# A change to a kernel

A Trainium2 kernel in raw Bass. Each change is traced through the code before it is run; then its result is given, and at the end why.

## The inputs

From the reference program:

~~~python
kernel_name = 'mk_adj_preln_d4_adj_r2_cc9ec0'
~~~

The reference program's inputs, by name, type and shape:

~~~text
x: float32 [16, 512, 128]
adj: float32 [16, 512, 512]
nodemask: float32 [16, 512]
L0_gnn_fc_w: float32 [128, 1024]
L0_gnn_fc_b: float32 [1024]
L0_gnn_q_w: float32 [128, 1]
L0_gnn_q_b: float32 [1]
L0_gnn_k_w: float32 [128, 1]
L0_gnn_k_b: float32 [1]
L0_gnn_fp_w: float32 [1024, 128]
L0_gnn_fp_b: float32 [128]
L1_gnn_W_w: float32 [128, 128]
L1_gnn_W_b: float32 [128]
L1_gnn_A: float32 [128, 128]
L1_gnn_gate_w: float32 [1, 256]
L1_gnn_gate_b: float32 [1]
L2_gnn_weight: float32 [5, 128, 128]
L2_gnn_w_ih: float32 [384, 128]
L2_gnn_w_hh: float32 [384, 128]
L2_gnn_b_ih: float32 [384]
L2_gnn_b_hh: float32 [384]
L3_gnn_w_se: float32 [3, 128]
L3_gnn_b_se: float32 [3]
L3_gnn_conv1_w: float32 [128, 128, 1]
L3_gnn_bn1_g: float32 [128]
L3_gnn_bn1_b: float32 [128]
L3_gnn_bn1_m: float32 [128]
L3_gnn_bn1_v: float32 [128]
L3_gnn_conv2_w: float32 [128, 128, 17]
L3_gnn_bn2_g: float32 [128]
L3_gnn_bn2_b: float32 [128]
L3_gnn_bn2_m: float32 [128]
L3_gnn_bn2_v: float32 [128]
L3_gnn_w_msg: float32 [128, 128]
L3_gnn_b_msg: float32 [128]
L3_gnn_w_ih: float32 [384, 256]
L3_gnn_b_ih: float32 [384]
L3_gnn_w_hh: float32 [384, 128]
L3_gnn_b_hh: float32 [384]
~~~

## The kernel

This version passes the check below. Parts that the changes do not touch are left out, as marked.

~~~python
import numpy as np
import concourse.bass as bass
from concourse import mybir
from contextlib import ExitStack
F32 = mybir.dt.float32
F32R = mybir.dt.float32r
ALU = mybir.AluOpType
ACT = mybir.ActivationFunctionType
GRAPHS, NODES, DIM = 16, 512, 128
P = 128
TILES = NODES // P
SLOTS = 2
ROUNDS = GRAPHS // SLOTS
HEADS = 8
LAYERS2 = 5
TAPS = 17
PAD = TAPS // 2
EPS = 1e-5
NEG0 = -1000000000.0
NEG1 = -9000000000000000.0
WIDTHS = [("WI2", LAYERS2 * 3 * DIM), ("c2", TAPS * DIM), ("M", HEADS * DIM), ("hh2", 3 * DIM), ("Ww", DIM), ("As", DIM),
          ("c1", DIM), ("msg", DIM), ("ih3c", 3 * DIM), ("ih3n", 3 * DIM), ("hh3", 3 * DIM)]
WCOL = {}
# ... lines 24 to 27 left out
WALL = _at
WFIRST = WCOL["M"]
COLS = (["fcb%d" % h for h in range(HEADS)] + ["qw", "kw", "fpb", "Wb", "gateb", "qb", "kb",
# ... lines 31 to 33 left out
CI = {n: i for i, n in enumerate(COLS)}
DCOLS = ["rz2r", "rz2z", "hn2", "rz3r", "rz3z", "hn3", "s1", "s2", "sh1", "sh2", "gb", "bias2", "bias1", "qkw",
         "t1", "t2", "r1", "r2", "tq"]
DI = {n: i for i, n in enumerate(DCOLS)}
PER = {
# ... lines 39 to 57 left out
ALTERNATING = {"s_banked", "s_masked", "s_negmax", "s_exped", "att", "dist_banked", "dist_exped", "weights3"}
def build(nc, x, adj, adjt, nmask, c2w, wraw, prew, fcw, fpw, cols_d, rows_d, out):
    with ExitStack() as ctx:
        def sb(name, shape, dt=F32):
            return ctx.enter_context(nc.sbuf_tensor(name, shape, dt))
        def sem(name):
            return ctx.enter_context(nc.semaphore(name))
        SL = range(SLOTS)
        WH = sb("WH", [P, WALL], F32R)
        WLO = sb("WLO", [P, WALL], F32R)
        VQH = sb("VQH", [P, 2 * HEADS], F32R)
        VQL = sb("VQL", [P, 2 * HEADS], F32R)
        VQ = sb("VQ", [P, 2 * HEADS])
        CQ = sb("CQ", [P, 2 * HEADS])
# ... lines 72 to 79 left out
        adjN = [sb(f"adjN{s}", [P, TILES, NODES]) for s in SL]
        adjT = [sb(f"adjT{s}", [P, TILES, NODES]) for s in SL]
        U = [sb(f"U{s}", [P, TILES, NODES]) for s in SL]
        AN = []
        PT = []
        for s in SL:
            with nc.sbuf_tensor(f"PT{s}", [P, TILES, NODES], F32) as pt:
                PT.append(pt)
            AN.append(sb(f"AN{s}", [P, TILES, NODES], F32R))
        F = [sb(f"F{s}", [P, 8, NODES]) for s in SL]
        G = [F[s][:, :, :].rearrange("p (t a) n -> p t (a n)", a=2) for s in SL]
        HS = [sb(f"HS{s}", [P, 2, NODES], F32R) for s in SL]
        R, tiles = [], []
        for s in SL:
            with nc.sbuf_tensor(f"tiles{s}", [P, TILES, NODES], F32) as t:
                tiles.append(t)
            R.append(sb(f"R{s}", [P, TILES, NODES], F32R))
        RELU = tiles[0]
        SC = [U[0], U[1], tiles[1]]
        C1, acc, Y = [], [], []
        for s in SL:
            with nc.sbuf_tensor(f"accY{s}", [P, 2, NODES], F32) as t:
# ... lines 102 to 104 left out
        HT = [sb(f"HT{s}", [P, NODES]) for s in SL]
        hN = [sb(f"hN{s}", [P, NODES]) for s in SL]
        X = [sb(f"X{s}", [P, TILES, DIM]) for s in SL]
        xin = [sb(f"xin{s}", [P, TILES, DIM]) for s in SL]
        nm = [sb(f"nm{s}", [P, TILES]) for s in SL]
        QK = [sb(f"QK{s}", [P, TILES, 2 * HEADS]) for s in SL]
# ... lines 111 to 120 left out
        B = [ctx.enter_context(nc.psum_tensor(f"banks{s}", [P, 4, 512], F32)) for s in SL]
        S = {name: sem(name) for name in PER}
        loaded = {n: [sem(f"{n}_loaded{s}") for s in SL] for n in ("xin", "adjN", "adjT", "nmask")}
# ... lines 124 to 131 left out
        w_split = sem("w_split")
        def after(name, turn, s, k=None):
            n = PER[name]
            k = n if k is None else k
            return S[name], turn * (SLOTS * n) + (SLOTS * (k - 1) + s + 1 if name in ALTERNATING else s * n + k)
        def tile_out(turn, s, j):
            return after("pt_act", turn, s) if j == TILES - 1 else after("pt_dve", turn, s, j + 1)
        def col(name):
            return cols[:, CI[name]:CI[name] + 1]
        def dcol(name):
            return dcols[:, DI[name]:DI[name] + 1]
        def part(t):
            return slice(t * P, (t + 1) * P)
        stage = [F[s][:, :, :].rearrange("p t n -> p (t n)") for s in SL]
        HH = [HS[s][:, 0, :] for s in SL]
        HL = [HS[s][:, 1, :] for s in SL]
# ... lines 148 to 152 left out
        def _(sp):
            def load(dst, src, signal):
                sp.dma_start(dst, src).then_inc(signal, 16)
            def nodes(t, g):
                return t[bass.ds(g, 1), :, :].rearrange("g (t p) n -> p (g t) n", p=P)
# ... lines 158 to 171 left out
            def round_of(it, more):
# ... lines 173 to 178 left out
                if more:
                    for s in SL:
                        sp.wait_ge(*after("adjacency", it, s))
                        load(adjN[s][:, :, :], nodes(adj, it * SLOTS + (SLOTS + s)), loaded["adjN"][s])
                    for s in SL:
                        sp.wait_ge(*after("residual", it * 4 + 2, s))
                        load(nm[s][:, :], nmask[bass.ds(it * SLOTS + (SLOTS + s), 1), :, :].rearrange("g p t -> p (g t)"),
                             loaded["nmask"][s])
# ... lines 187 to 189 left out
                for s in SL:
                    sp.wait_ge(*after("residual", it * 4 + 3, s))
                    sp.dma_start(nodes(out, it * SLOTS + s), X[s][:, :, :]).then_inc(x_free[s], 16)
            with sp.Fori(0, ROUNDS - 1) as it:
# ... lines 194 to 198 left out
        def _(pool):
# ... lines 200 to 211 left out
            UNITS = HEADS * SLOTS
            def rstd_of(s, turn):
                pool.wait_ge(*after("variance", turn, s))
                pool.tensor_tensor(rstd[s][:, :], var[s][:, :], mhalf[:, :], ALU.pow).then_inc(S["rstd"], 1)
            for s in SL:
                rstd_of(s, 0)
            with pool.Fori(0, ROUNDS) as it:
                for s in SL:
                    pool.wait_ge(loaded["adjN"][s], it * 32 + 16)
                    pool.tensor_tensor(tick_pool[:, s:s + 1], mhalf[:, 0:1], mhalf[:, 0:1], ALU.add)
                    pool.tensor_scalar(adjN[s][:, :, :], adjN[s][:, :, :], -1.0, -NEG0, ALU.add, ALU.mult)\
                        .then_inc(S["mask0"], 1)
                def whole(s, turn):
                    pool.wait_ge(*after("h_low", it * 4 + turn + 1, s))
                    pool.tensor_tensor(HT[s][:, :], HH[s].bitcast(F32), HL[s].bitcast(F32), ALU.add).then_inc(S["h"], 1)
                def lift(u, t):
                    turn = it * HEADS + u // SLOTS
                    pool.wait_ge(*after("relu", turn, u % SLOTS, t + 1))
                    pool.tensor_tensor(SC[u % 3][:, t, :], SC[u % 3][:, t, :], RELU[:, t, :], ALU.add)\
                        .then_inc(S["lifted"], 1)
# ... lines 232 to 249 left out
                for layer in range(LAYERS2 - 1):
                    for s in SL:
                        pool.wait_ge(*after("h_new_high", it * (LAYERS2 - 1) + layer, s))
                        pool.tensor_tensor(HL[s], HT[s][:, :], HH[s].bitcast(F32), ALU.subtract)\
                            .then_inc(S["h_new_low"], 1)
                for s in SL:
                    rstd_of(s, it * 4 + 3)
                for s in SL:
                    whole(s, 2)
                for t in range(TILES):
                    for s in SL:
# ... lines 261 to 266 left out
        def _(pe):
            def mm3(dst, w, xs, start=True, stop=True):
                pe.matmul(dst, w[0], xs[0], start=start, stop=False)
                pe.matmul(dst, w[0], xs[1], start=False, stop=False)
                return pe.matmul(dst, w[1], xs[0], start=False, stop=stop)
            def W(name, j=0, n=DIM):
                a = WCOL[name] + j * DIM
                return WH[:, a:a + n], WLO[:, a:a + n]
# ... lines 275 to 292 left out
            def transpose_in(s, turn):
                pe.wait_ge(*after("normed", turn, s))
                for t in range(TILES):
                    last = pe.transpose(B[s][:, 0, part(t)], hN[s][:, part(t)], ident[:, :])
                last.then_inc(S["h_banked"], 1)
            for s in SL:
                transpose_in(s, 0)
            with pe.Fori(0, ROUNDS) as it:
                def transpose_out(s, layer, y):
                    for t in range(TILES):
                        last = pe.transpose(B[s][:, 1, part(t)], y[:, part(t)], ident[:, :])
                    last.then_inc(S["y_banked"], 1)
                def query_keys(s):
                    pe.wait_ge(*after("h_low", it * 4, s))
                    for t in range(TILES):
                        last = mm3(B[s][:, 1, 16 * t:16 * t + 16], (HH[s][:, part(t)], HL[s][:, part(t)]),
                                   (VQH[:, :], VQL[:, :]))
                    last.then_inc(S["qk_banked"], 1)
                def values(s, t):
                    for half in range(2):
                        signal = "g_dve" if half else "g_act"
                        if t >= 2:
                            pe.wait_ge(*after(signal, it, s, t - 1))
                        elif s == 1:
                            pe.wait_ge(*after(signal, it, 0, t + 3))
                        mm3(B[t % 2][:, 2 + half, :], (HH[s][:, part(t)], HL[s][:, part(t)]),
                            W("M", 4 * half, 4 * DIM)).then_inc(S["g_banked"], 1)
                def rows_of(s, bank, column):
                    for t in range(TILES):
                        last = pe.transpose(B[s][:, bank, part(t)], column(t).broadcast_to([P, P]), ident[:, :])
                    return last
                def key_rows(u):
                    h, s = u // SLOTS, u % SLOTS
                    if h == 0:
                        pe.wait_ge(*after("qk", it, s))
                    else:
                        pe.wait_ge(*after("masked", it * HEADS + h - 1, s))
                    rows_of(s, 0, lambda t: QK[s][:, t, HEADS + h:HEADS + h + 1]).then_inc(S["kb_banked"], 1)
                UNITS = HEADS * SLOTS
# ... lines 332 to 370 left out
                                last.then_inc(S["o_banked"], 1)
                for s in SL:
                    transpose_in(s, it * 4 + 1)
                for s in SL:
                    pe.wait_ge(*after("h_low", it * 4 + 1, s))
                    pe.wait_ge(*after("residual", it * 4, s))
                    mm3(B[s][:, 1, :], W("Ww"), (HH[s], HL[s])).then_inc(S["h1_banked"], 1)
                for s in SL:
                    pe.wait_ge(*after("h1_low", it, s))
# ... lines 380 to 390 left out
                            pe.wait_ge(*after("s_masked", it, s, t - 1))
                        mm3(B[s][:, t % 2, :], (R[s][:, 2, part(t)], R[s][:, 3, part(t)]),
                            (R[s][:, 0, :], R[s][:, 1, :])).then_inc(S["s_banked"], 1)
                for s in SL:
                    pe.wait_ge(*after("h1_scaled", it, s))
                    for t in range(TILES):
                        pe.wait_ge(*after("att", it, s, t + 1))
                        last = pe.matmul(B[s][:, 2, :], F[s][:, 1, part(t)], PT[s][:, t, :], start=(t == 0),
                                         stop=(t == TILES - 1))
                    last.then_inc(S["hp_banked"], 1)
                for s in SL:
                    pe.wait_ge(*after("h", it * 3, s))
                    pe.matmul(B[s][:, 3, :], col("gw1").broadcast_to([P, P]), HT[s][:, :], start=True, stop=False)
                    pe.wait_ge(*after("hp", it, s))
                    pe.matmul(B[s][:, 3, :], col("gw2").broadcast_to([P, P]), F[s][:, 2, :], start=False, stop=True)\
                        .then_inc(S["gate_banked"], 1)
                for s in SL:
                    pe.wait_ge(*after("y1", it, s))
                    transpose_out(s, 1, Y[s])
                for s in SL:
                    transpose_in(s, it * 4 + 2)
                for n in range(LAYERS2 * SLOTS + 1):
                    s, layer = n % SLOTS, n // SLOTS
                    o, before = (n - 1) % SLOTS, (n - 1) // SLOTS
                    turn = it * LAYERS2 + layer
                    h, agg, agg_o = (HH[s], HL[s]), (R[s][:, 2, :], R[s][:, 3, :]), (R[o][:, 2, :], R[o][:, 3, :])
                    if n < LAYERS2 * SLOTS:
                        if layer == 0:
                            pe.wait_ge(*after("h", it * 3 + 1, s))
                        else:
                            pe.wait_ge(*after("h_new", it * (LAYERS2 + 1) + layer - 1, s))
                        for t in range(TILES):
                            last = pe.transpose(B[s][:, 0, part(t)], HT[s][:, part(t)], ident[:, :])
# ... lines 424 to 426 left out
                    if n < LAYERS2 * SLOTS:
                        if layer == 0:
                            pe.wait_ge(*after("h_low", it * 4 + 2, s))
                        else:
                            pe.wait_ge(*after("h_new_low", it * (LAYERS2 - 1) + layer - 1, s))
                        mm3(B[s][:, 2, :], W("hh2", 0), h, stop=False)
                        pe.wait_ge(*after("rows_low", turn, s))
                        pe.wait_ge(*after("adjacency", it, s))
                        for t in range(TILES):
                            for k in range(2):
                                last = pe.matmul(B[s][:, 1, :], R[s][:, k, part(t)], AN[s][:, t, :],
                                                 start=(t == 0 and k == 0), stop=(t == TILES - 1 and k == 1))
                        last.then_inc(S["agg_banked"], 1)
                        mm3(B[s][:, 3, :], W("hh2", 2), h).then_inc(S["hn_banked"], 1)
                        mm3(B[s][:, 0, :], W("hh2", 1), h, stop=False)
                        pe.wait_ge(*after("agg_low", turn, s))
                        mm3(B[s][:, 2, :], W("WI2", 3 * layer), agg, start=False).then_inc(S["r_banked"], 1)
                        mm3(B[s][:, 1, :], W("WI2", 3 * layer + 2), agg).then_inc(S["in_banked"], 1)
                for s in SL:
                    pe.wait_ge(*after("h_new", it * (LAYERS2 + 1) + LAYERS2 - 1, s))
                    transpose_out(s, 2, HT[s])
                for s in SL:
                    transpose_in(s, it * 4 + 3)
                for s in SL:
                    pe.wait_ge(*after("h_low", it * 4 + 3, s))
                    pe.wait_ge(*after("residual", it * 4 + 2, s))
                    mm3(B[s][:, 1, :], W("c1"), (HH[s], HL[s])).then_inc(S["c1_banked"], 1)
                    for t in range(TILES):
                        mm3(B[s][:, 3, part(t)], (HH[s][:, part(t)], HL[s][:, part(t)]), W("msg"), stop=False)
                        last = pe.matmul(B[s][:, 3, part(t)], rows[0:1, 1, :], rows[0:1, 0, :], start=False, stop=True)
                    last.then_inc(S["msg_banked"], 1)
                    pe.wait_ge(*after("h", it * 3 + 2, s))
                    pe.matmul(B[s][0:5, 2, :], cols[:, CI["se0"]:CI["se0"] + 5], HT[s][:, :])\
                        .then_inc(S["s3_banked"], 1)
                for s in SL:
# ... lines 462 to 487 left out
                for s in SL:
                    if s == 1:
                        pe.wait_ge(*after("r", it * (LAYERS2 + 1) + LAYERS2, 0))
                        transpose_in(0, it * 4 + 4)
                    h, c, n = (HH[s], HL[s]), (R[s][:, 0, :], R[s][:, 1, :]), (R[s][:, 2, :], R[s][:, 3, :])
# ... lines 493 to 503 left out
                    mm3(B[s][:, 1, :], W("ih3n", 1), n, start=False).then_inc(S["z_banked"], 1)
                pe.wait_ge(*after("h_new", it * (LAYERS2 + 1) + LAYERS2, 0))
                transpose_out(0, 3, Y[0])
                pe.wait_ge(*after("r", it * (LAYERS2 + 1) + LAYERS2, 1))
                transpose_in(1, it * 4 + 4)
                pe.wait_ge(*after("h_new", it * (LAYERS2 + 1) + LAYERS2, 1))
                transpose_out(1, 3, Y[1])
        @block.scalar
        def _(act):
# ... lines 513 to 517 left out
            act.wait_ge(setup_dve, 7)
            def h_high(s, turn):
                act.wait_ge(*after("h_banked", turn, s))
                act.activation(HH[s], B[s][:, 0, :], ACT.Relu).then_inc(S["h_high"], 1)
            for s in SL:
                h_high(s, 0)
            with act.Fori(0, ROUNDS) as it:
                def g_copy(s, t):
                    act.wait_ge(*after("g_banked", it, s, 2 * t + 1))
                    act.activation(G[s][:, t, 0:4 * DIM], B[t % 2][:, 2, :], ACT.Copy).then_inc(S["g_act"], 1)
                def relu(u, t):
                    h, s = u // SLOTS, u % SLOTS
                    act.wait_ge(*after("masked", it * HEADS + h, s, t + 1))
                    if u >= 1:
                        act.wait_ge(*after("lifted", it * HEADS + (u - 1) // SLOTS, (u - 1) % SLOTS, t + 1))
                    act.activation(RELU[:, t, :], SC[u % 3][:, t, :], ACT.Relu, bias=Q99[s][:, t, h:h + 1], scale=99.0)\
                        .then_inc(S["relu"], 1)
                def softmax_exp(u, t):
                    h, s = u // SLOTS, u % SLOTS
                    turn = it * HEADS + h
                    if t == 0:
                        act.wait_ge(*after("exp_bias", turn, s))
                    act.wait_ge(*after("lifted", turn, s, t + 1))
                    act.activation(SC[u % 3][:, t, :], SC[u % 3][:, t, :], ACT.Exp, bias=nmx[s][:, t:t + 1], scale=0.01,
                                   accum_out=den[s][:, t:t + 1]).then_inc(S["exped"], 1)
                def tile_copy(u, j):
                    h, s = u // SLOTS, u % SLOTS
                    turn = it * HEADS + h
                    if h >= 1:
                        act.wait_ge(*after("o_banked", turn - 1, s))
                    act.wait_ge(*after("pt_banked", turn, s, j + 1))
                    act.activation(PT[s][:, j, :], B[j % 2][:, 1, :], ACT.Copy).then_inc(S["pt_act"], 1)
                UNITS = HEADS * SLOTS
# ... lines 551 to 576 left out
                for s in SL:
                    act.wait_ge(*after("hp_banked", it, s))
                    act.activation(F[s][:, 2, :], B[s][:, 2, :], ACT.Relu).then_inc(S["hp"], 1)
                for s in SL:
                    act.wait_ge(*after("gate_banked", it, s))
                    act.activation(F[s][:, 3, :], B[s][:, 3, :], ACT.Tanh, bias=dcol("gb"), scale=0.5)\
                        .then_inc(S["gate"], 1)
                def gate_act(s, cell, signal, bank, tile, bias, func):
                    act.wait_ge(*after(signal + "_banked", cell, s))
                    act.activation(F[s][:, tile, :], B[s][:, bank, :], func, bias=dcol(bias), scale=0.5)\
                        .then_inc(S[signal], 1)
                def cand_act(s, cell, bias):
                    act.wait_ge(*after("cand_b", cell, s))
                    act.activation(F[s][:, 4, :], F[s][:, 3, :], ACT.Tanh, bias=col(bias)).then_inc(S["cand"], 1)
                for s in SL:
                    act.wait_ge(*after("h_banked", it * 4 + 2, s))
                    act.activation(HT[s][:, :], B[s][:, 0, :], ACT.Relu).then_inc(S["h"], 1)
                    act.wait_ge(*after("h", it * 3 + 1, s))
                    act.activation(HH[s], HT[s][:, :], ACT.Copy).then_inc(S["h_high"], 1)
                for n in range(LAYERS2 * SLOTS + 1):
                    s, layer = n % SLOTS, n // SLOTS
                    o, before = (n - 1) % SLOTS, (n - 1) // SLOTS
                    turn, cell = it * LAYERS2 + layer, it * (LAYERS2 + 1) + layer
# ... lines 600 to 611 left out
                    if end and before < LAYERS2 - 1:
                        act.wait_ge(*after("h_new", cell_o, o))
                        act.activation(HH[o], HT[o][:, :], ACT.Copy).then_inc(S["h_new_high"], 1)
                    if start:
                        gate_act(s, cell, "r", 2, 0, "rz2r", ACT.Tanh)
                for s in SL:
                    h_high(s, it * 4 + 3)
                for s in SL:
                    act.wait_ge(*after("c1_banked", it, s))
                    act.activation(F[s][:, 6, :], B[s][:, 1, :], ACT.Relu, bias=dcol("sh1"), scale=dcol("s1"))\
                        .then_inc(S["c1_high"], 1)
# ... lines 623 to 656 left out
        def _(dve):
# ... lines 658 to 660 left out
            def c2(a, n=1):
                return cols[:, CI[a]:CI[a] + n]
            def d2(a, n=1):
                return dcols[:, DI[a]:DI[a] + n]
            dve.tensor_scalar(d2("t1", 2), c2("v1", 2), EPS, None, ALU.add).then_inc(setup_dve, 1)
            dve.tensor_tensor(d2("qkw"), c2("qw"), c2("kw"), ALU.add)
            for l in "23":
# ... lines 668 to 693 left out
            dve.tensor_tensor(WLO[:, 0:WFIRST], stage[0], WH[:, 0:WFIRST].bitcast(F32),
                              ALU.subtract).then_inc(w_split, 1)
            dve.wait_ge(setup_dve, 6)
            dve.tensor_tensor(d2("sh1", 2), c2("b1", 2), d2("t1", 2), ALU.subtract)
            dve.wait_ge(setup_act, 1)
            dve.tensor_tensor(VQL[:, :], VQ[:, :], VQH[:, :].bitcast(F32), ALU.subtract).then_inc(setup_dve, 1)
            dve.wait_ge(w_split, 3)
            dve.tensor_tensor(WLO[:, WFIRST:WALL], stage[1][:, 0:WALL - WFIRST],
                              WH[:, WFIRST:WALL].bitcast(F32), ALU.subtract).then_inc(w_split, 1)
            def norm_stats(s, turn, src):
                for t in range(TILES):
                    last = dve.bn_stats(bst[s][:, t, :], src[s][:, t, :])
                last.then_inc(S["stats"], 1)
                dve.wait_ge(*after("stats", turn, s))
                dve.memset(tick_dve[:, 0, s:s + 1], 0.0)
                for t in range(TILES):
                    last = dve.bn_aggr(mv[s][:, t, :], bst[s][:, t, :])
                last.then_inc(S["aggregated"], 1)
                dve.wait_ge(*after("aggregated", turn, s))
                dve.tensor_scalar(var[s][:, :], mv[s][:, :, 1], EPS, None, ALU.add).then_inc(S["variance"], 1)
            def norm_scale(s, turn, src):
                dve.wait_ge(*after("rstd", turn, s))
                for t in range(TILES):
                    last = dve.tensor_scalar(hN[s][:, part(t)], src[s][:, t, :], mv[s][:, t, 0:1], rstd[s][:, t:t + 1],
                                             ALU.subtract, ALU.mult)
                last.then_inc(S["normed"], 1)
            def h_low(s, turn):
                dve.wait_ge(*after("h_high", turn, s))
                dve.scalar_tensor_tensor(HL[s], B[s][:, 0, :], 0.0, HH[s].bitcast(F32), ALU.max, ALU.subtract)\
                    .then_inc(S["h_low"], 1)
            for s in SL:
                dve.wait_ge(loaded["xin"][s], 16)
                norm_stats(s, 0, xin)
            for s in SL:
                norm_scale(s, 0, xin)
            for s in SL:
                h_low(s, 0)
            with dve.Fori(0, ROUNDS) as it:
                def norm(layer):
                    turn = it * 4 + layer
                    for s in SL:
                        dve.wait_ge(*after("residual", turn - 1, s))
                        norm_stats(s, turn, X)
                    for s in SL:
                        norm_scale(s, turn, X)
                    for s in SL:
                        if layer == 2:
                            dve.wait_ge(*after("h_high", turn, s))
                            dve.tensor_tensor(HL[s], HT[s][:, :], HH[s].bitcast(F32), ALU.subtract).then_inc(S["h_low"], 1)
                        else:
                            h_low(s, turn)
                def add_residual(s, layer):
                    turn = it * 4 + layer
                    if layer == 0:
                        dve.wait_ge(*after("tanh0", it, s))
                        dve.wait_ge(*after("x_half", it, s))
                        last = dve.scalar_tensor_tensor(X[s][:, :, :], Y[s].rearrange("p (t n) -> p t n", t=TILES), 0.5,
                                                        X[s][:, :, :], ALU.mult, ALU.add)
                    else:
                        dve.wait_ge(*after("y_banked", it * 3 + layer - 1, s))
                    y = B[s][:, 1, :].rearrange("p (t n) -> p t n", t=TILES)
                    if layer == 2:
                        dve.wait_ge(loaded["nmask"][s], it * 16 + 16)
                        for t in range(TILES):
                            last = dve.scalar_tensor_tensor(X[s][:, t, :], y[:, t, :], nm[s][:, t:t + 1], X[s][:, t, :],
                                                            ALU.mult, ALU.add)
                    elif layer > 0:
                        last = dve.tensor_tensor(X[s][:, :, :], y, X[s][:, :, :], ALU.add)
                    last.then_inc(S["residual"], 1)
                def query_keys(s):
                    dve.wait_ge(*after("qk_banked", it, s))
                    dve.tensor_tensor(QK[s][:, :, :], B[s][:, 1, 0:64].rearrange("p (t c) -> p t c", t=TILES),
                                      CQ[:, :].unsqueeze(1).broadcast_to([P, TILES, 2 * HEADS]), ALU.add).then_inc(S["qk"], 1)
                    dve.wait_ge(*after("qk", it, s))
                    dve.tensor_scalar(Q99[s][:, :, :], QK[s][:, :, 0:HEADS], 99.0, None, ALU.mult).then_inc(S["q99"], 1)
                def g_copy(s, t):
                    dve.wait_ge(*after("g_banked", it, s, 2 * t + 2))
                    dve.tensor_copy(G[s][:, t, 4 * DIM:8 * DIM], B[t % 2][:, 3, :]).then_inc(S["g_dve"], 1)
# ... lines 772 to 784 left out
                def exp_bias(u):
                    h, s = u // SLOTS, u % SLOTS
                    turn = it * HEADS + h
                    dve.wait_ge(*after("masked", turn, s))
                    dve.scalar_tensor_tensor(kq[s][:, :], kmax[s][:, :], -1.0, QK[s][:, :, h], ALU.mult, ALU.subtract)\
                        .then_inc(S["kmax_q"], 1)
                    dve.wait_ge(*after("kmax_q", turn, s))
                    dve.scalar_tensor_tensor(kmax[s][:, :], kq[s][:, :], 0.01, kq[s][:, :], ALU.mult, ALU.min)\
                        .then_inc(S["neg_max"], 1)
                    if u >= 2:
                        dve.wait_ge(*after("exped", turn - 1, s))
                    dve.wait_ge(*after("neg_max", turn, s))
                    dve.scalar_tensor_tensor(nmx[s][:, :], QK[s][:, :, h], 0.01, kmax[s][:, :], ALU.mult, ALU.add)\
                        .then_inc(S["exp_bias"], 1)
                def denominators(u):
                    h, s = u // SLOTS, u % SLOTS
                    dve.wait_ge(*after("exped", it * HEADS + h, s))
                    dve.reciprocal(rden[s][:, :], den[s][:, :]).then_inc(S["rden"], 1)
                def tile_copy(u, j):
                    h, s = u // SLOTS, u % SLOTS
                    turn = it * HEADS + h
                    if h >= 1 and j == 0:
                        dve.wait_ge(*after("o_banked", turn - 1, s))
                    dve.wait_ge(*after("pt_banked", turn, s, j + 1))
                    dve.tensor_copy(PT[s][:, j, :], B[j % 2][:, 1, :]).then_inc(S["pt_dve"], 1)
                def add_head(u):
                    h, s = u // SLOTS, u % SLOTS
                    turn = it * HEADS + h
                    if h == 0:
                        dve.wait_ge(*after("acc_start", it, s))
                    else:
                        dve.wait_ge(*after("o_added", turn - 1, s))
                    dve.wait_ge(*after("rden", turn, s))
                    dve.wait_ge(*after("o_banked", turn, s))
                    for t in range(TILES):
                        last = dve.scalar_tensor_tensor(acc[s][:, part(t)], B[s][:, 2 + h % 2, part(t)], rden[s][:, t:t + 1],
                                                        acc[s][:, part(t)], ALU.mult, ALU.add)
                    last.then_inc(S["o_added"], 1)
                UNITS = HEADS * SLOTS
# ... lines 824 to 830 left out
                for u in range(-1, UNITS + 2):
# ... lines 832 to 841 left out
                        exp_bias(u + 1)
                    if 0 <= u - 2 < UNITS:
                        add_head(u - 2)
                    if u == 1:
                        for s in SL:
                            dve.wait_ge(x_free[s], it * 16 + 16)
                            dve.tensor_scalar(X[s][:, :, :], xin[s][:, :, :], 0.5, None, ALU.add).then_inc(S["x_half"], 1)
                for s in SL:
                    add_residual(s, 0)
                norm(1)
                for s in SL:
                    dve.wait_ge(loaded["adjT"][s], it * 16 + 16)
                    dve.tensor_scalar(U[s][:, :, :], adjT[s][:, :, :], 0.0, NEG1, ALU.is_le, ALU.mult)\
                        .then_inc(S["mask1"], 1)
# ... lines 856 to 882 left out
                    for t in range(TILES):
                        last = dve.tensor_scalar(F[s][:, 1, part(t)], B[s][:, 3, part(t)], rden[s][:, t:t + 1], None, ALU.mult)
                    last.then_inc(S["h1_scaled"], 1)
                for s in SL:
                    dve.wait_ge(*after("h", it * 3, s))
                    dve.wait_ge(*after("hp", it, s))
                    dve.tensor_tensor(F[s][:, 4, :], HT[s][:, :], F[s][:, 2, :], ALU.subtract).then_inc(S["h_less_hp"], 1)
                for s in SL:
                    dve.wait_ge(*after("gate", it, s))
                    dve.wait_ge(*after("h_less_hp", it, s))
                    dve.scalar_tensor_tensor(F[s][:, 5, :], F[s][:, 3, :], 1.0, F[s][:, 4, :], ALU.add, ALU.mult)\
                        .then_inc(S["gate_e"], 1)
                for s in SL:
                    dve.wait_ge(*after("gate_e", it, s))
                    dve.scalar_tensor_tensor(Y[s], F[s][:, 5, :], 0.5, F[s][:, 2, :], ALU.mult, ALU.add)\
                        .then_inc(S["y1"], 1)
                for s in SL:
                    add_residual(s, 1)
                def cand_a(s, cell):
                    dve.wait_ge(*after("hn", cell, s))
                    dve.wait_ge(*after("r", cell, s))
                    dve.scalar_tensor_tensor(F[s][:, 3, :], F[s][:, 0, :], 1.0, F[s][:, 2, :], ALU.add, ALU.mult)\
                        .then_inc(S["cand_a"], 1)
                def cand_b(s, cell, in_bank):
                    dve.wait_ge(*after("cand_a", cell, s))
                    dve.wait_ge(*after("in_banked", cell, s))
                    dve.tensor_tensor(F[s][:, 3, :], B[s][:, in_bank, :], F[s][:, 3, :], ALU.add).then_inc(S["cand_b"], 1)
                def cell_zh(s, cell):
                    dve.wait_ge(*after("z", cell, s))
                    dve.scalar_tensor_tensor(F[s][:, 5, :], F[s][:, 1, :], 1.0, HT[s][:, :], ALU.add, ALU.mult)\
                        .then_inc(S["zh"], 1)
                    dve.tensor_scalar(F[s][:, 6, :], F[s][:, 1, :], -0.5, 0.5, ALU.mult, ALU.add).then_inc(S["z_rest"], 1)
                def cell_end(s, cell, dst):
                    dve.wait_ge(*after("cand", cell, s))
                    dve.wait_ge(*after("z_rest", cell, s))
                    dve.tensor_tensor(F[s][:, 4, :], F[s][:, 6, :], F[s][:, 4, :], ALU.mult).then_inc(S["z_cand"], 1)
                    dve.wait_ge(*after("z_cand", cell, s))
                    dve.scalar_tensor_tensor(dst, F[s][:, 5, :], 0.5, F[s][:, 4, :], ALU.mult, ALU.add)\
                        .then_inc(S["h_new"], 1)
                for s in SL:
                    dve.wait_ge(loaded["adjN"][s], it * 32 + 32)
                    dve.wait_ge(*after("hp_banked", it, s))
                    dve.tensor_scalar(AN[s][:, :, :], adjN[s][:, :, :], 0.0, None, ALU.not_equal)\
                        .then_inc(S["adjacency"], 1)
                norm(2)
                for n in range(LAYERS2 * SLOTS + 1):
                    s, layer = n % SLOTS, n // SLOTS
                    o, before = (n - 1) % SLOTS, (n - 1) // SLOTS
# ... lines 931 to 944 left out
                        dve.wait_ge(*after("agg_high", turn, s))
                        dve.tensor_tensor(R[s][:, 3, :], B[s][:, 1, :], R[s][:, 2, :].bitcast(F32), ALU.subtract)\
                            .then_inc(S["agg_low"], 1)
                for s in SL:
                    add_residual(s, 2)
                norm(3)
                for s in SL:
                    for edge in (0, PAD + NODES):
                        dve.memset(C1[s][:, :, edge:edge + PAD].bitcast(F32), 0.0)
                for s in SL:
                    dve.wait_ge(*after("c1_high", it, s))
                    dve.tensor_tensor(C1[s][:, 1, PAD:PAD + NODES], F[s][:, 6, :],
                                      C1[s][:, 0, PAD:PAD + NODES].bitcast(F32), ALU.subtract).then_inc(S["c1_low"], 1)
                for s in SL:
                    dve.wait_ge(loaded["xin"][s], it * 16 + 32)
                    norm_stats(s, it * 4 + 4, xin)
                for s in SL:
# ... lines 962 to 982 left out
def kernel(**inputs):
# ... lines 984 to 988 left out
    def wide(a):
        return _np.ascontiguousarray(a).reshape(P, -1)
# ... lines 991 to 998 left out
    def spread(a):
        return _np.broadcast_to(a.reshape(1, 1), (P, 1))
    def head(a):
        z = _np.zeros((P, 1), _np.float32)
        z[:a.size, 0] = a
        return z
    def gates(a):
        return wide(a.reshape(3, DIM).T)
# ... lines 1007 to 1021 left out
    for name, a in host:
        a = _np.ascontiguousarray(a)
        arrays[f"in_{name}_dram"] = a
        args.append(nc.dram_tensor(f"in_{name}_dram", a.shape, _mybir.dt.from_np(a.dtype), kind="ExternalInput").ap())
    args.append(nc.dram_tensor("out_0_dram", (GRAPHS, NODES, DIM), _mybir.dt.float32, kind="ExternalOutput").ap())
# ... lines 1027 to 1030 left out
~~~

## The check

Each version is built for the chip and then run in the instruction-level simulator with its race detector on. The run must end, and the outputs must be finite and agree with the reference within bounds. A version can fail by a data race, a semaphore race, a deadlock, NaN or inf, wrong values, a read of memory that it has not written, or a refusal by the build. The simulator fills memory that was never written with NaN and refuses most reads of bytes that still belong to an earlier tile.

## Change 1, to the kernel above

~~~diff
--- before.py
+++ after.py
@@ -371,7 +371,6 @@
                                 last.then_inc(S["o_banked"], 1)
                 for s in SL:
                     transpose_in(s, it * 4 + 1)
-                for s in SL:
                     pe.wait_ge(*after("h_low", it * 4 + 1, s))
                     pe.wait_ge(*after("residual", it * 4, s))
                     mm3(B[s][:, 1, :], W("Ww"), (HH[s], HL[s])).then_inc(S["h1_banked"], 1)
@@ -391,24 +390,28 @@
                             pe.wait_ge(*after("s_masked", it, s, t - 1))
                         mm3(B[s][:, t % 2, :], (R[s][:, 2, part(t)], R[s][:, 3, part(t)]),
                             (R[s][:, 0, :], R[s][:, 1, :])).then_inc(S["s_banked"], 1)
-                for s in SL:
+                def attend(s):
                     pe.wait_ge(*after("h1_scaled", it, s))
                     for t in range(TILES):
                         pe.wait_ge(*after("att", it, s, t + 1))
                         last = pe.matmul(B[s][:, 2, :], F[s][:, 1, part(t)], PT[s][:, t, :], start=(t == 0),
                                          stop=(t == TILES - 1))
                     last.then_inc(S["hp_banked"], 1)
-                for s in SL:
+                def gate(s):
                     pe.wait_ge(*after("h", it * 3, s))
                     pe.matmul(B[s][:, 3, :], col("gw1").broadcast_to([P, P]), HT[s][:, :], start=True, stop=False)
                     pe.wait_ge(*after("hp", it, s))
                     pe.matmul(B[s][:, 3, :], col("gw2").broadcast_to([P, P]), F[s][:, 2, :], start=False, stop=True)\
                         .then_inc(S["gate_banked"], 1)
-                for s in SL:
-                    pe.wait_ge(*after("y1", it, s))
-                    transpose_out(s, 1, Y[s])
-                for s in SL:
-                    transpose_in(s, it * 4 + 2)
+                attend(0)
+                gate(0)
+                attend(1)
+                pe.wait_ge(*after("y1", it, 0))
+                transpose_out(0, 1, Y[0])
+                gate(1)
+                transpose_in(0, it * 4 + 2)
+                pe.wait_ge(*after("y1", it, 1))
+                transpose_out(1, 1, Y[1])
                 for n in range(LAYERS2 * SLOTS + 1):
                     s, layer = n % SLOTS, n // SLOTS
                     o, before = (n - 1) % SLOTS, (n - 1) // SLOTS
@@ -439,15 +442,19 @@
                         last.then_inc(S["agg_banked"], 1)
                         mm3(B[s][:, 3, :], W("hh2", 2), h).then_inc(S["hn_banked"], 1)
                         mm3(B[s][:, 0, :], W("hh2", 1), h, stop=False)
+                        if n == LAYERS2 * SLOTS - 1:
+                            pe.wait_ge(*after("h_new", it * (LAYERS2 + 1) + LAYERS2 - 1, 0))
+                            transpose_out(0, 2, HT[0])
                         pe.wait_ge(*after("agg_low", turn, s))
                         mm3(B[s][:, 2, :], W("WI2", 3 * layer), agg, start=False).then_inc(S["r_banked"], 1)
                         mm3(B[s][:, 1, :], W("WI2", 3 * layer + 2), agg).then_inc(S["in_banked"], 1)
-                for s in SL:
-                    pe.wait_ge(*after("h_new", it * (LAYERS2 + 1) + LAYERS2 - 1, s))
-                    transpose_out(s, 2, HT[s])
-                for s in SL:
+                    if n == 0:
+                        transpose_in(1, it * 4 + 2)
+                for s in SL:
+                    if s == 1:
+                        pe.wait_ge(*after("h_new", it * (LAYERS2 + 1) + LAYERS2 - 1, 1))
+                        transpose_out(1, 2, HT[1])
                     transpose_in(s, it * 4 + 3)
-                for s in SL:
                     pe.wait_ge(*after("h_low", it * 4 + 3, s))
                     pe.wait_ge(*after("residual", it * 4 + 2, s))
                     mm3(B[s][:, 1, :], W("c1"), (HH[s], HL[s])).then_inc(S["c1_banked"], 1)
@@ -577,7 +584,6 @@
                 for s in SL:
                     act.wait_ge(*after("hp_banked", it, s))
                     act.activation(F[s][:, 2, :], B[s][:, 2, :], ACT.Relu).then_inc(S["hp"], 1)
-                for s in SL:
                     act.wait_ge(*after("gate_banked", it, s))
                     act.activation(F[s][:, 3, :], B[s][:, 3, :], ACT.Tanh, bias=dcol("gb"), scale=0.5)\
                         .then_inc(S["gate"], 1)
@@ -588,11 +594,12 @@
                 def cand_act(s, cell, bias):
                     act.wait_ge(*after("cand_b", cell, s))
                     act.activation(F[s][:, 4, :], F[s][:, 3, :], ACT.Tanh, bias=col(bias)).then_inc(S["cand"], 1)
-                for s in SL:
+                def h_of(s):
                     act.wait_ge(*after("h_banked", it * 4 + 2, s))
                     act.activation(HT[s][:, :], B[s][:, 0, :], ACT.Relu).then_inc(S["h"], 1)
                     act.wait_ge(*after("h", it * 3 + 1, s))
                     act.activation(HH[s], HT[s][:, :], ACT.Copy).then_inc(S["h_high"], 1)
+                h_of(0)
                 for n in range(LAYERS2 * SLOTS + 1):
                     s, layer = n % SLOTS, n // SLOTS
                     o, before = (n - 1) % SLOTS, (n - 1) // SLOTS
@@ -614,9 +621,10 @@
                         act.activation(HH[o], HT[o][:, :], ACT.Copy).then_inc(S["h_new_high"], 1)
                     if start:
                         gate_act(s, cell, "r", 2, 0, "rz2r", ACT.Tanh)
+                    if n == 0:
+                        h_of(1)
                 for s in SL:
                     h_high(s, it * 4 + 3)
-                for s in SL:
                     act.wait_ge(*after("c1_banked", it, s))
                     act.activation(F[s][:, 6, :], B[s][:, 1, :], ACT.Relu, bias=dcol("sh1"), scale=dcol("s1"))\
                         .then_inc(S["c1_high"], 1)
@@ -701,6 +709,8 @@
             dve.tensor_tensor(WLO[:, WFIRST:WALL], stage[1][:, 0:WALL - WFIRST],
                               WH[:, WFIRST:WALL].bitcast(F32), ALU.subtract).then_inc(w_split, 1)
             def norm_stats(s, turn, src):
+                if src is X:
+                    dve.wait_ge(*after("residual", turn - 1, s))
                 for t in range(TILES):
                     last = dve.bn_stats(bst[s][:, t, :], src[s][:, t, :])
                 last.then_inc(S["stats"], 1)
@@ -729,19 +739,6 @@
             for s in SL:
                 h_low(s, 0)
             with dve.Fori(0, ROUNDS) as it:
-                def norm(layer):
-                    turn = it * 4 + layer
-                    for s in SL:
-                        dve.wait_ge(*after("residual", turn - 1, s))
-                        norm_stats(s, turn, X)
-                    for s in SL:
-                        norm_scale(s, turn, X)
-                    for s in SL:
-                        if layer == 2:
-                            dve.wait_ge(*after("h_high", turn, s))
-                            dve.tensor_tensor(HL[s], HT[s][:, :], HH[s].bitcast(F32), ALU.subtract).then_inc(S["h_low"], 1)
-                        else:
-                            h_low(s, turn)
                 def add_residual(s, layer):
                     turn = it * 4 + layer
                     if layer == 0:
@@ -842,13 +839,19 @@
                         exp_bias(u + 1)
                     if 0 <= u - 2 < UNITS:
                         add_head(u - 2)
+                    if u == UNITS:
+                        add_residual(0, 0)
+                        norm_stats(0, it * 4 + 1, X)
+                        norm_scale(0, it * 4 + 1, X)
                     if u == 1:
                         for s in SL:
                             dve.wait_ge(x_free[s], it * 16 + 16)
                             dve.tensor_scalar(X[s][:, :, :], xin[s][:, :, :], 0.5, None, ALU.add).then_inc(S["x_half"], 1)
-                for s in SL:
-                    add_residual(s, 0)
-                norm(1)
+                add_residual(1, 0)
+                norm_stats(1, it * 4 + 1, X)
+                h_low(0, it * 4 + 1)
+                norm_scale(1, it * 4 + 1, X)
+                h_low(1, it * 4 + 1)
                 for s in SL:
                     dve.wait_ge(loaded["adjT"][s], it * 16 + 16)
                     dve.tensor_scalar(U[s][:, :, :], adjT[s][:, :, :], 0.0, NEG1, ALU.is_le, ALU.mult)\
@@ -883,21 +886,39 @@
                     for t in range(TILES):
                         last = dve.tensor_scalar(F[s][:, 1, part(t)], B[s][:, 3, part(t)], rden[s][:, t:t + 1], None, ALU.mult)
                     last.then_inc(S["h1_scaled"], 1)
-                for s in SL:
-                    dve.wait_ge(*after("h", it * 3, s))
-                    dve.wait_ge(*after("hp", it, s))
-                    dve.tensor_tensor(F[s][:, 4, :], HT[s][:, :], F[s][:, 2, :], ALU.subtract).then_inc(S["h_less_hp"], 1)
-                for s in SL:
+                def gate_mix(s):
                     dve.wait_ge(*after("gate", it, s))
                     dve.wait_ge(*after("h_less_hp", it, s))
                     dve.scalar_tensor_tensor(F[s][:, 5, :], F[s][:, 3, :], 1.0, F[s][:, 4, :], ALU.add, ALU.mult)\
                         .then_inc(S["gate_e"], 1)
-                for s in SL:
                     dve.wait_ge(*after("gate_e", it, s))
                     dve.scalar_tensor_tensor(Y[s], F[s][:, 5, :], 0.5, F[s][:, 2, :], ALU.mult, ALU.add)\
                         .then_inc(S["y1"], 1)
-                for s in SL:
-                    add_residual(s, 1)
+                def less_hp(s):
+                    dve.wait_ge(*after("h", it * 3, s))
+                    dve.wait_ge(*after("hp", it, s))
+                    dve.tensor_tensor(F[s][:, 4, :], HT[s][:, :], F[s][:, 2, :], ALU.subtract).then_inc(S["h_less_hp"], 1)
+                def nonzero(s):
+                    dve.wait_ge(loaded["adjN"][s], it * 32 + 32)
+                    dve.wait_ge(*after("hp_banked", it, s))
+                    dve.tensor_scalar(AN[s][:, :, :], adjN[s][:, :, :], 0.0, None, ALU.not_equal)\
+                        .then_inc(S["adjacency"], 1)
+                def h_low_of_h(s):
+                    dve.wait_ge(*after("h_high", it * 4 + 2, s))
+                    dve.tensor_tensor(HL[s], HT[s][:, :], HH[s].bitcast(F32), ALU.subtract).then_inc(S["h_low"], 1)
+                less_hp(0)
+                gate_mix(0)
+                nonzero(0)
+                add_residual(0, 1)
+                norm_stats(0, it * 4 + 2, X)
+                less_hp(1)
+                norm_scale(0, it * 4 + 2, X)
+                gate_mix(1)
+                nonzero(1)
+                h_low_of_h(0)
+                add_residual(1, 1)
+                norm_stats(1, it * 4 + 2, X)
+                norm_scale(1, it * 4 + 2, X)
                 def cand_a(s, cell):
                     dve.wait_ge(*after("hn", cell, s))
                     dve.wait_ge(*after("r", cell, s))
@@ -919,12 +940,6 @@
                     dve.wait_ge(*after("z_cand", cell, s))
                     dve.scalar_tensor_tensor(dst, F[s][:, 5, :], 0.5, F[s][:, 4, :], ALU.mult, ALU.add)\
                         .then_inc(S["h_new"], 1)
-                for s in SL:
-                    dve.wait_ge(loaded["adjN"][s], it * 32 + 32)
-                    dve.wait_ge(*after("hp_banked", it, s))
-                    dve.tensor_scalar(AN[s][:, :, :], adjN[s][:, :, :], 0.0, None, ALU.not_equal)\
-                        .then_inc(S["adjacency"], 1)
-                norm(2)
                 for n in range(LAYERS2 * SLOTS + 1):
                     s, layer = n % SLOTS, n // SLOTS
                     o, before = (n - 1) % SLOTS, (n - 1) // SLOTS
@@ -945,9 +960,17 @@
                         dve.wait_ge(*after("agg_high", turn, s))
                         dve.tensor_tensor(R[s][:, 3, :], B[s][:, 1, :], R[s][:, 2, :].bitcast(F32), ALU.subtract)\
                             .then_inc(S["agg_low"], 1)
-                for s in SL:
-                    add_residual(s, 2)
-                norm(3)
+                    if n == 0:
+                        h_low_of_h(1)
+                    if n == LAYERS2 * SLOTS - 1:
+                        add_residual(0, 2)
+                        norm_stats(0, it * 4 + 3, X)
+                        norm_scale(0, it * 4 + 3, X)
+                h_low(0, it * 4 + 3)
+                add_residual(1, 2)
+                norm_stats(1, it * 4 + 3, X)
+                norm_scale(1, it * 4 + 3, X)
+                h_low(1, it * 4 + 3)
                 for s in SL:
                     for edge in (0, PAD + NODES):
                         dve.memset(C1[s][:, :, edge:edge + PAD].bitcast(F32), 0.0)
~~~

### Trace

1. Hunks in diff order.
 - PE, first norm: the second `for s in SL:` goes, so `transpose_in(s, it*4+1)` and the `Ww` product run per slot (B[s] banks 0 and 1; h_banked, h1_banked).
 - PE, gate: `attend` and `gate` interleave across slots (banks 2 and 3, then `transpose_out` in bank 1). `transpose_in(1, it*4+2)` moves to the end of trip n=0.
 - PE, tail: `transpose_out(0, 2, HT[0])` moves into n=9. `transpose_out(1, 2, HT[1])` moves into the s=1 trip of a merged loop holding `transpose_in(s, it*4+3)`, c1, msg and s3.
 - ACT: hp and gate merge per slot; `h_of(1)` moves to the end of n=0; `h_high(s, it*4+3)` and c1 merge per slot.
 - DVE: the residual wait moves into `norm_stats`; `norm` is dissolved into per-slot pieces at u=16, around the gate, at n=0, at n=9 and after the loop. `nonzero` moves earlier.
 - Pool and SP are not edited.

2. DVE at u=16: `add_residual(0, 0)` waits for tanh0 and x_half of slot 0. x_half was issued at u=1. tanh0 of slot 0 needs head 7 of slot 0, u=14, and `add_head(u - 2)` at u=16 is exactly `add_head(14)`, issued just before. Only `add_head(15)` remains, at u=17. The ACT lines for tanh0 and the DVE tile copies are left out, so that placement cannot be closed further. `norm_stats` waits residual before reading X[0], and `src is X` is false for `xin`, so turns 0 and 4 take no new wait.

3. PE, first norm. Does `Ww` for slot 0 overwrite B[0] bank 1 while unit 15's tiles (`B[j % 2][:, 1, :]`) are being copied out? PE issues it after the last o matmuls, which consume the copied PT tiles; the waits guarding those matmuls are among lines left out. Slot 1's `transpose_in` waits normed(1), which DVE issues after `norm_scale(1, it*4+1)`. On the printed DVE order, `h_low(0)` precedes that and needs only h_high(0), which follows PE's slot 0 transpose. No cycle appears here.

4. The gate section. DVE runs `less_hp(0)`, `gate_mix(0)`, `nonzero(0)`, `add_residual(0, 1)`. PE runs attend(0), gate(0), attend(1), then `transpose_out(0, 1, Y[0])` after y1 of slot 0. ACT runs hp(0), gate(0), hp(1), gate(1), which matches. DVE then needs hp(1), available after attend(1). `gate_mix(1)` needs gate(1), which PE issues after slot 0's transpose_out. Each wait is met.
   AN[0] shares bytes with PT[0], because the PT allocation is released before AN is made. `nonzero(0)` waits hp_banked of slot 0, the completion of attend(0)'s reads of PT[0]. That closes it.

5. HT[0] is overwritten by ACT in `h_of(0)`. Readers are PE's gate(0) matmul and `less_hp(0)`. `h_of(0)` waits h_banked, from a transpose later on PE than gate(0). The Trainium skill's TensorE page says matmuls complete in program order. That transpose waited normed(0), issued after `less_hp(0)`. Both readers are done.

6. Counts. h has one increment per slot and turn: Pool gives 6it+1 and 6it+2, ACT 6it+3 and 6it+4, Pool 6it+5 and 6it+6. ACT's first increment follows PE's gate(1), which waits for h at 6it+2, so the order holds. h_low, h_high, h_banked, normed, residual and y_banked still rise slot 0 then slot 1 inside each turn, from the printed orders.

7. Trip n=0: PE issues this trip's products for slot 0's layer 0, then `transpose_in(1, it*4+2)`. DVE issued `norm_scale(1, it*4+2)` before the loop, so normed is met. ACT's `h_of(1)` follows gate r of slot 0; DVE's `h_low_of_h(1)` follows agg_low of n=0. PE's n=1 waits for h and h_low of slot 1, both then available.

8. Trip n=9 (s=1, layer 4): PE waits h_new of slot 0, cell it*6+4, before waiting agg_low. DVE's `agg_low` was the last statement of the loop body before the additions, so that cell end comes no later than it; the exact lines are left out. B[0] bank 1 was last read by `cand_b`, ahead of h_new. DVE then runs `add_residual(0, 2)`, `norm_stats(0, it*4+3)` and `norm_scale(0, it*4+3)`. Pool reaches `rstd_of(0, it*4+3)` after the h_new_low loop, whose last item is layer 3 of slot 1, made at n=8. This is met.

9. The merged PE tail, trip s=0 with it=0. It runs `transpose_in(0, 3)`, waits h_low turn 3 slot 0 and residual turn 2 slot 0, issues c1 and msg, and then reaches the unchanged line `pe.wait_ge(*after("h", it * 3 + 2, s))`, value 5, before the s3 matmul. Only after it does trip s=1 issue `transpose_out(1, 2, HT[1])`.
   Who gives h its fifth increment? ACT's two bring it to 4. The fifth is Pool's `whole(0, 2)`. Pool's printed order is `for s in SL: rstd_of(s, it * 4 + 3)` and only then `for s in SL: whole(s, 2)`. So `rstd_of(1, 3)` stands ahead of `whole(0, 2)`.

10. Can `rstd_of(1, 3)` proceed? It waits variance of turn 3, slot 1. DVE gives that in `norm_stats(1, it*4+3, X)`, which follows `add_residual(1, 2)`. That function waits `after("y_banked", it * 3 + layer - 1, s)`, turn 1, slot 1: value 1·2 + 1 + 1 = 4. The y_banked increments so far are slots 0 and 1 for layer 1, and slot 0 at n=9: 3 in all. The fourth is `transpose_out(1, 2, HT[1])` on PE, which stands behind the h wait of step 9.
    The ring is PE (h at 5) → Pool `whole(0, 2)` → Pool `rstd_of(1, 3)` → DVE `add_residual(1, 2)` → PE `transpose_out(1, 2)`. All four edges are printed lines, and Pool's two loops are adjacent with nothing left out between them. The old PE order issued both transpose_outs before any h wait, so the ring did not exist there.

11. ACT afterwards: `h_high(0, 3)`, c1 of slot 0, then `h_high(1, 3)`, which waits for PE. It supplies neither h nor y_banked in this stretch, so it cannot break the ring.

12. Weighing: steps 2, 3 and 8 leave hidden placements, but nothing printed there fails. The ring of step 10 holds on every schedule, in the first round, before any output is stored. The forecast is a hang there, with PE, Pool and DVE waiting on each other.

Verdict before the run: it deadlocks (chance of passing: 3 in 100).

### Result

The version deadlocked.

~~~text
DeadlockException: Deadlock detected!
simulate(): machine quiescent with 21 timeline(s) still parked — deadlock:
  core 0 I-2359: parked on SemWait { wait: SyncWait { sync_type: semaphore, id: 108, ant_name: Some("h"), wait_mode: sem_ge_reg, wait_value: None, wait_reg: Some("PE_tmp_2356") }, receive_overhead_ns: 29 }
  core 0 I-3592: parked on SemWait { wait: SyncWait { sync_type: semaphore, id: 184, ant_name: Some("s3_banked"), wait_mode: sem_ge_reg, wait_value: None, wait_reg: Some("Activation_tmp_3298") }, receive_overhead_ns: 8 }
  core 0 I-5023: parked on SemWait { wait: SyncWait { sync_type: semaphore, id: 109, ant_name: Some("y_banked"), wait_mode: sem_ge_reg, wait_value: None, wait_reg: Some("DVE_tmp_5020") }, receive_overhead_ns: 11 }
  core 0 I-5197: parked on SemWait { wait: SyncWait { sync_type: semaphore, id: 110, ant_name: Some("residual"), wait_mode: sem_ge_reg, wait_value: None, wait_reg: Some("SP_tmp_142") }, receive_overhead_ns: 0 }
  core 0 I-604: parked on SemWait { wait: SyncWait { sync_type: semaphore, id: 102, ant_name: Some("variance"), wait_mode: sem_ge_reg, wait_value: None, wait_reg: Some("Pool_tmp_597") }, receive_overhead_ns: 35 }
[cut]
~~~

## Trying a fix

Steps 9 and 10 found it: PE's I-2359 waits for `h`, DVE's I-5023 for `y_banked`, Pool's I-604 for `variance`. The repair must free slot 0's `whole` from slot 1's `rstd_of`; on Pool, because ACT, at `s3_banked`, likely also needs slot 0's product first.

~~~diff
--- before.py
+++ after.py
@@ -255,5 +255,4 @@
                 for s in SL:
                     rstd_of(s, it * 4 + 3)
-                for s in SL:
                     whole(s, 2)
                 for t in range(TILES):
~~~

`whole(0, 2)` now needs only `h_low(0, it * 4 + 3)`, which DVE issues before `add_residual(1, 2)`. PE then passes `h`, issues slot 0's `s3_banked` product and reaches `transpose_out(1, 2, HT[1])`. The increments of `h` and `rstd` keep their order, and `HT[0]`'s last transpose precedes the write. The remaining risk is a race or a wait in left-out ACT, Pool or tail lines that the hang hid. Chance of passing: 82 in 100.

The patched version passed the check.

The run confirms that the Pool edit alone opens the ring; the patched version was not run on a chip. It cures the fault and keeps the merged PE tail, at the price of placing `rstd_of(1, it * 4 + 3)` behind `whole(0, 2)`. "Needs only" names the direct wait: `rstd_of(0, it * 4 + 3)` still stands ahead. The ACT reason guesses at left-out lines, and issuing `transpose_out(1, 2, HT[1])` before the `h` wait would also open the ring.

## Why change 1 failed

The rule comes from the code: each engine takes its waits in program order, so a ring of waits across engines never clears. Before the change, PE put both slots' layer-2 transposes ahead of the wait, which made Pool's two loops, each over both slots, harmless.

A chip would hang too: the Trainium skill's hang page lists unsatisfiable semaphore waits as a cause.

The trace in hindsight. The forecast was right, with the right cause. Steps 9 and 10 decided it, and the patched version's pass bears them out.

Step 11 is false where it says ACT, after c1 of slot 0, is at "`h_high(1, 3)`, which waits for PE": the message parks Activation on `s3_banked`, a wait in left-out ACT lines. The ring is unaffected.

Steps 2, 3 and 8 rested on left-out lines. The hang showed that the run got through them in the round that hung; which round is not printed, so step 12's "in the first round" comes from the code. The patched version's pass settles them for the remaining rounds.

To carry over. When per-slot loops are merged on one engine, check the engines that still run both slots before signalling: if the merged slot 0 waits for such a signal before slot 1's work is issued, look for a ring back to that work.
